# A change to a kernel

A Trainium2 kernel in raw Bass. Each change is traced through the code before it is run; then its result is given, and at the end why.

## The inputs

From the reference program:

~~~python
kernel_name = 'mk_audio_tower_d1_tok_audfeat512_r4_d1804e'
~~~

The reference program's inputs, by name, type and shape:

~~~text
x: float32 [32, 750, 128]
L0_tok_q_w: float32 [128, 128]
L0_tok_q_b: float32 [128]
L0_tok_k_w: float32 [128, 128]
L0_tok_k_b: float32 [128]
L0_tok_v_w: float32 [128, 128]
L0_tok_v_b: float32 [128]
L0_tok_o_w: float32 [128, 128]
L0_tok_o_b: float32 [128]
L0_tok_ln1_g: float32 [128]
L0_tok_ln1_b: float32 [128]
L0_tok_f1_w: float32 [128, 512]
L0_tok_f1_b: float32 [512]
L0_tok_f2_w: float32 [512, 128]
L0_tok_f2_b: float32 [128]
L0_tok_ln2_g: float32 [128]
L0_tok_ln2_b: float32 [128]
L0_tok_conv_w: float32 [128, 128, 3]
L0_tok_conv_b: float32 [128]
L0_attn_norm_w: float32 [128]
L0_attn_W_in: float32 [128, 256]
L0_attn_conv_w: float32 [128, 1, 4]
L0_attn_conv_b: float32 [128]
L0_attn_W_dt: float32 [128, 128]
L0_attn_b_dt: float32 [128]
L0_attn_W_B: float32 [128, 32]
L0_attn_W_C: float32 [128, 32]
L0_attn_W_out: float32 [128, 128]
L0_attn_log_A: float32 [128]
L0_attn_D_param: float32 [128]
L0_attn_W_ffn1: float32 [128, 256]
L0_attn_W_ffn2: float32 [256, 128]
L0_attn_W_merge: float32 [256, 128]
L0_ffn_switch_w: float32 [16, 128]
L0_ffn_switch_b: float32 [16]
L0_ffn_expert_w: float32 [16, 128, 128]
L0_ffn_expert_b: float32 [16, 128]
~~~

## The kernel

This version passes the check below. Parts that the changes do not touch are left out, as marked.

~~~python
from contextlib import ExitStack
import numpy as np
import concourse.bass as bass
from concourse import mybir
F32 = mybir.dt.float32
BF16 = mybir.dt.bfloat16
ALU = mybir.AluOpType
ACT = mybir.ActivationFunctionType
AX = mybir.AxisListType
B, L, D = 32, 750, 128
H, HD = 8, 16
LC, NL = 125, 6
# ... lines 13 to 18 left out
T, NT = 375, 3
DS = 32
E = 16
CAP = int(1.2 * B * T / E)
R = B * H
RG = R // 128
BIG = 16.0
VECS = ["q_b", "k_b", "v_b", "o_b", "ln1_g", "ln1_b", "f2_b", "ln2_g", "ln2_b", "conv_b",
        "norm_w", "aconv_b", "b_dt", "log_A", "D_param"]
F1B = len(VECS)
ACW = F1B + NF
# ... lines 30 to 32 left out
def later(count):
    return not isinstance(count, int) or count > 0
class Steps:
    def __init__(self, clip, per_clip, before=0):
# ... lines 37 to 42 left out
def build(nc, x, w, out):
    ctx = ExitStack()
    with ctx:
# ... lines 46 to 53 left out
        ps = ctx.enter_context(nc.psum_tensor("ps", [128, 8, 512], F32))
# ... lines 55 to 79 left out
        ew_t = sb("ew_t", [128, E * 128])
# ... lines 81 to 109 left out
        with nc.Block() as block:
# ... lines 111 to 130 left out
            def _(pool):
                chain = [0]
                def made(ins):
                    ins.then_inc(s_const, 1)
# ... lines 135 to 202 left out
            def _(dve):
# ... lines 204 to 210 left out
                for k in range(4):
                    dve.tensor_copy(ew_t[:, 512 * k:512 * k + 512], ps[:, 4 + k, :]).then_inc(s_copied, 1)
# ... lines 213 to 225 left out
        with ExitStack() as part, nc.Block() as block:
# ... lines 227 to 239 left out
            def _(sp):
                def load(j, k):
                    if later(j - 1):
# ... lines 243 to 251 left out
                with sp.Fori(1, B // 2) as i:
# ... lines 253 to 255 left out
                for k in range(2):
                    store(B - 2 + k, k)
                for k in range(2):
                    sp.wait_ge(s_no[k], 16 * (B // 2))
            @block.tensor
            def _(pe):
                def turn_x(j, k, i):
                    pe.wait_ge(s_in[k], 16 * i + 16)
                    if later(j):
# ... lines 265 to 269 left out
                def queries(j, k):
                    pe.wait_ge(s_xc, j + 1)
                    if later(j):
# ... lines 273 to 276 left out
                def norms(j, k):
                    pe.wait_ge(s_sq, j + 1)
                    if later(j):
# ... lines 280 to 293 left out
                with pe.Fori(1, B // 2 - 1) as i:
                    pair(i)
                pair(B // 2 - 1, more=False)
            @block.scalar
            def _(act):
                def pair(i):
                    for k in range(2):
                        act.wait_ge(s_q, 2 * i + k + 1)
                        if later(2 * i + k - 1):
# ... lines 303 to 305 left out
                with act.Fori(1, B // 2) as i:
                    pair(i)
            @block.vector
            def _(dve):
                def copy_x(j, k):
                    dve.wait_ge(s_xt, j + 1)
                    if later(j - 1):
                        dve.wait_ge(s_q, j - 1)
                    dve.tensor_copy(xt[:, k], ps[:, 0:2, 0:LH]).then_inc(s_xc, 1)
                def copy_norms(j, k, i):
                    dve.wait_ge(s_n, j + 1)
                    if later(16 * i):
# ... lines 318 to 327 left out
                with dve.Fori(1, B // 2 - 1) as i:
                    pair(i)
                pair(B // 2 - 1, more=False)
        with ExitStack() as part, nc.Block() as block:
            work = part.enter_context(nc.sbuf_tensor("k_work", [128, RG, L], F32))
            mask = part.enter_context(nc.sbuf_tensor("k_mask", [128, RG, L], F32))
            count = part.enter_context(nc.sbuf_tensor("k_count", [128, RG, L], F32))
# ... lines 335 to 354 left out
            def _(dve):
                dve.wait_ge(s_l, 16)
                def find(i, g):
                    if later(i):
# ... lines 359 to 412 left out
def layers(nc, part, v):
    ps, ident, center, mean, vec = v["ps"], v["ident"], v["center"], v["mean"], v["vec"]
# ... lines 415 to 417 left out
    sw_t, ew_t, eb, sb_row, neg_a = (v[n] for n in ("sw_t", "ew_t", "eb", "sb_row", "neg_a"))
# ... lines 419 to 451 left out
    ff = sb("ff", [128, NF, 2, LH])
    fused = sb("fused", [128, L + 2])
    pooled = sb("pooled", [128, T])
    part_rows = ff[0:LC, :, :, :].rearrange("p k n l -> p (k n l)")[:, 0:2048].rearrange("p (s e d) -> p s e d", s=2, e=8)
# ... lines 456 to 471 left out
    sct = sb("sct", [LC, NT, 128])
    bt = sb("bt", [DS, T])
    ct = sb("ct", [DS, T])
    gm = sb("gm", [LC, NT, T])
    hn = sb("hn", [128, T])
    xf = sb("xf", [128, T])
    lg = sb("lg", [LC, NT, E])
    ex = sb("ex", [LC, NT, E])
    key = sb("key", [LC, NT, E])
    oh = sb("oh", [LC, NT, E])
    oh16 = sb("oh16", [LC, NT, E], BF16)
    cnt = sb("cnt", [LC, NT, E])
    m3 = sb("m3", [LC, 8, NT])
    wgt = sb("wgt", [LC, NT, E])
# ... lines 486 to 488 left out
    acc = sb("acc", [LC, NT, 128])
    def sems(names):
        return {n: sem(n) for n in names.split()}
    sA = sems("""x_loaded x_turned xt_ready mean_ready k_done qv_done means_done kt_ready q_ready v_ready qb_ready
        mv_ready mo_done mo_ready place_ready pick_ready gathered blk_ready scored max_ready prob_ready
        prob_turned probt_dve probt_act av_done ablk_ready z_done z_ready z_parts z_res z_part2 place_loaded
        spread_ready spread_done ao_ready x_kept res_ready a_dve pool_seen zeroed""")
    sB = sems("""center1 cen1 squared1 var1 rstd1 hid1 f1_done ff_act ff_dve center2 cen2 squared2 var2 rstd2
        hid2 fused_ready conv_done pooled_ready h_ready b_dve b_act""")
    sC = sems("""c_center c_squared c_var c_rstd u_ready xn_ready xs_done z_proj xp_ready th_z sz_ready g_done g_ready
# ... lines 499 to 505 stand in the diff
        while q < QC * (c + 1):
            h = q // KTOP
            n = min(KTOP * (h + 1), QC * (c + 1)) - q
            runs.append((c, q - QC * c, n, h))
            q += n
    def turns(turn, eng, extra=0):
        turn(0, None, None)
        turn(1, 0, None)
        turn(2, 1, 0)
        with eng.Fori(3, B - 1) as i:
            turn(i, i - 1, i - 2)
        turn(B - 1, B - 2, B - 3, more=False)
        turn(None, B - 1, B - 2)
        turn(None, None, B - 1)
    with nc.Block() as block:
        @block.sync
        def _(sp):
            def load_x(a):
                if later(a):
# ... lines 525 to 527 left out
            def load_places(a):
                if later(a):
# ... lines 530 to 534 left out
            def turn(a, b, c, more=True):
                if a is not None and more:
                    load_x(a + 1)
                    load_places(a + 1)
                if c is not None:
                    sp.wait_ge(sC["rows_ready"], NT * c + NT)
                    sp.dma_start(out[bass.ds(c, 1)].rearrange("a (c p) d -> p (a c) d", p=LC), acc[:, :, :])\
                      .then_inc(sC["stored"], 16)
# ... lines 543 to 545 left out
            sp.wait_ge(sC["stored"], 16 * B)
        @block.gpsimd
        def _(pool):
            for one in (blk, fused, xp, run):
                pool.memset(one[:, :], 0.0).then_inc(sA["zeroed"], 1)
            def picks(a):
                pool.wait_ge(sA["place_ready"], a + 1)
                if later(a):
# ... lines 554 to 557 left out
                    for h in range(H):
                        last = pool.tensor_scalar(pick[:, c, KTOP * h:KTOP * h + KTOP], kept_iota[0:LC, :],
                                                  place[:, c, h:h + 1], None, ALU.is_equal)
                    last.then_inc(sA["pick_ready"], 1)
            def keep_x(a):
                pool.wait_ge(sA["xt_ready"], a + 1)
                if later(a):
                    pool.wait_ge(sB["center1"], a)
                if not isinstance(a, int):
                    pool.sem_inc(sA["pool_seen"], 1)
# ... lines 568 to 574 stand in the diff
                pool.wait_ge(sC["c_pool"], steps.next())
                pool.tensor_tensor(rows[:, 0, :], rows[:, 0, :], rows[:, 1, :], ALU.add).then_inc(sC["summed"], 1)
                pool.wait_ge(sC["summed"], NT * c + k + 1)
                pool.wait_ge(sC["acc_ready"], NT * c + k + 1)
                pool.tensor_tensor(acc[:, k, :], acc[:, k, :], rows[:, 0, :], ALU.add).then_inc(sC["rows_ready"], 1)
            def turn(a, b, c, more=True):
                if a is not None:
                    keep_x(a)
                if a is not None and more:
                    picks(a + 1)
                if c is not None:
                    steps = Steps(c, 2 * NT)
                    for k in range(NT):
# ... lines 588 to 592 left out
        def _(pe):
            pe.wait_ge(sA["zeroed"], 4)
            def turn_x(a):
                pe.wait_ge(sA["x_loaded"], 16 * a + 16)
                if later(a):
# ... lines 598 to 602 left out
            def keys(a):
                pe.wait_ge(sA["xt_ready"], a + 1)
                if later(a):
# ... lines 606 to 634 left out
            def scores(a, c):
                if c == 0:
                    pe.wait_ge(sA["blk_ready"], a + 1)
                else:
                    pe.wait_ge(sA["prob_ready"], NC * a + c)
                for n in range(2):
                    last = pe.matmul(ps[0:QC, n, 0:LH], blk[:, QC * c:QC * c + QC], kt[:, n, :],
                                     start=True, stop=True)
                last.then_inc(sA["scored"], 1)
            def turn_probs(a, c):
                pe.wait_ge(sA["prob_ready"], NC * a + c + 1)
                if c == 0:
                    pe.wait_ge(sA["mo_ready"], a + 1)
                    if later(2 * a - 2):
                        pe.wait_ge(sC["g_ready"], 2 * a - 2)
                else:
                    pe.wait_ge(sA["probt_dve"], NC * a + c)
                    pe.wait_ge(sA["probt_act"], NC * a + c)
                for m in range(NL):
                    last = pe.transpose(ps[0:LC, 2 + m // 3, QC * (m % 3):QC * (m % 3) + QC],
                                        prob[:, c % 2, LC * m:LC * m + LC], ident[0:QC, 0:QC])
                last.then_inc(sA["prob_turned"], 1)
# ... lines 657 to 669 left out
                                     ablk[:, QC * c:QC * c + QC], wo[:, :], start=True, stop=True)
                last.then_inc(sA["z_done"], 1)
            def spread_rows(a, n):
                pe.wait_ge(sA["spread_ready"], NC * a + NC)
                pe.wait_ge(sA["z_parts"], 2 * a + 2)
                pe.wait_ge(sA["z_part2"], a + 1)
                for k in range(3):
                    for c in range(NC):
                        last = pe.matmul(ps[:, 2 + n, 0:LH], zpart[k][:, c, :], spread[:, c, LH * n:LH * n + LH],
                                         start=(k == 0 and c == 0), stop=(k == 2 and c == NC - 1))
# ... lines 680 to 685 stand in the diff
                for n in range(2):
                    last = pe.matmul(ps[:, 4 + n, 0:LH], center[:, :], res[:, n, :], start=True, stop=True)
                last.then_inc(sB["center1"], 1)
            def variance(b, k):
                pe.wait_ge(sB[f"cen{k}"], b + 1)
                pe.wait_ge(sB[f"squared{k}"], b + 1)
                for n in range(2):
                    last = pe.matmul(ps[:, 4 + n, 0:LH], mean[:, :], bsq[:, n, :], start=True, stop=True)
                last.then_inc(sB[f"var{k}"], 1)
            def widen(b, k):
                if k == 0:
                    pe.wait_ge(sB["hid1"], b + 1)
                else:
                    pe.wait_ge(sB["ff_act"], NF * b + k)
                    pe.wait_ge(sB["ff_dve"], NF * b + k)
                for n in range(2):
                    last = pe.matmul(ps[:, 4 + n, 0:LH], f1w[:, 128 * k:128 * k + 128], hid[:, n, :],
                                     start=True, stop=True)
                last.then_inc(sB["f1_done"], 1)
# ... lines 705 to 715 left out
                a, m = ((0, LH + 1), (LH + 1, LH - 1))[n]
                for k in range(3):
                    last = pe.matmul(ps[:, 4 + n, 0:m], cw[:, k, :], fused[:, a + k:a + k + m],
                                     start=(k == 0), stop=(k == 2))
                last.then_inc(sB["conv_done"], 1)
            def product(bank, lhs, rhs, done=None, rows=128, start=True, stop=True):
                last = pe.matmul(ps[0:rows, bank, 0:T], lhs, rhs, start=start, stop=stop)
                if done:
                    last.then_inc(sC[done], 1)
            def c_center(c, k):
# ... lines 726 to 733 stand in the diff
                    product(6, center[:, :], hn[:, :], "c_center")
            def c_variance(c, k):
                pe.wait_ge(sC["c_squared"], 3 * c + k + 1)
                product(7, mean[:, :], csq[:, :], "c_var")
            def project(c):
                pe.wait_ge(sC["xn_ready"], c + 1)
                product(6, w_in[:, 0:128], xn[:, :], "xs_done")
                product(7, w_in[:, 128:256], xn[:, :], "z_proj")
            def c_widen(a, c):
                if a is None:
                    pe.wait_ge(sA["ao_ready"], B)
                else:
                    pe.wait_ge(sA["v_ready"], a + 1)
                    pe.wait_ge(sA["mo_ready"], a + 1)
                for k in range(2):
                    product(2 + k, ffn1[:, 128 * k:128 * k + 128], xn[:, :], "g_done")
            def time_steps(c):
                pe.wait_ge(sC["xs_ready"], c + 1)
                pe.wait_ge(sC["sz_ready"], c + 1)
                product(6, w_dt[:, :], xs, "dt_done")
                product(7, w_bc[:, :], xs, "bc_done", rows=2 * DS)
# ... lines 755 to 763 left out
            def turn_scaled(c):
                pe.wait_ge(sC["gm_ready"], c + 1)
                pe.wait_ge(sC["scl_ready"], c + 1)
                for k in range(NT):
                    last = pe.transpose(ps[0:LC, 6, 128 * k:128 * k + 128], dtx[:, LC * k:LC * k + LC], ident[:, :])
                last.then_inc(sC["scl_turned"], 1)
            def scan_sum(c):
                pe.wait_ge(sC["sct_ready"], c + 1)
                for k in range(NT):
                    last = pe.matmul(ps[:, 7, LC * k:T], sct[:, k, :], gm[:, k, LC * k:T], start=(k == 0),
                                     stop=(k == NT - 1), skip_group_check=True)
# ... lines 775 to 780 left out
            def logits(c):
                pe.wait_ge(sC["xf_ready"], c + 1)
                pe.wait_ge(sC["c_rstd"], 3 * c + 3)
                for k in range(NT):
                    last = pe.matmul(ps[0:LC, 7, 384 + E * k:384 + E * k + E], xf[:, LC * k:LC * k + LC], sw_t[:, :],
                                     start=True, stop=True)
                last.then_inc(sC["logit_done"], 1)
                for k in range(NT):
                    last = pe.matmul(ps[0:LC, 6, 128 * k:128 * k + 128], xf[:, LC * k:LC * k + LC], ident[:, :],
                                     start=True, stop=True)
                last.then_inc(sC["own_done"], 1)
            def counts(c):
                pe.wait_ge(sC["oh_ready"], c + 1)
                for k in range(NT + 1):
                    for m in range(min(k + 1, NT)):
                        last = pe.matmul(ps[0:LC, 7, 384 + E * k:384 + E * k + E],
                                         (causal16 if m == k else ones16)[:, :], oh16[:, m, :],
                                         start=(m == 0), stop=(m == min(k, NT - 1)))
                last.then_inc(sC["cnt_done"], 1)
            def turn_weights(c):
                pe.wait_ge(sC["wgt_ready"], c + 1)
                for k in range(NT):
                    last = pe.transpose(ps[0:E, 7, LC * k:LC * k + LC], wgt[:, k, :], ident[0:LC, 0:LC])
                last.then_inc(sC["wt_done"], 1)
            def own_rows(c):
                pe.wait_ge(sC["wt_ready"], c + 1)
                for k in range(NT):
                    at = slice(LC * k, LC * k + LC)
# ... lines 809 to 825 stand in the diff
                if C: c_center(c, 0)
                if Bb: center1(b)
                if A: keys(a)
                if C: c_variance(c, 0)
# ... lines 830 to 859 stand in the diff
                if C: c_variance(c, 2)
                if A: turn_probs(a, 9)
                if C: logits(c)
                if A: attend(a)
                if C: counts(c)
                if A: attend_out(a)
                if Bb: conv(b, 0)
# ... lines 867 to 878 stand in the diff
        def _(act):
            act.wait_ge(sA["zeroed"], 4)
            A_SETS = "natural_log_exp_and_others", "gelu_and_others"
            def copy_x(a):
                act.wait_ge(sA["x_turned"], a + 1)
                if later(a):
                    act.wait_ge(sA["x_kept"], a)
                act.activation(xt[:, :, :], ps[:, 0:2, 0:LH], ACT.Copy).then_inc(sA["xt_ready"], 1)
            def copy_keys(a):
# ... lines 888 to 894 left out
            def exps(a, c):
                act.wait_ge(sA["max_ready"], NC * a + c + 1)
                if c >= 2:
                    act.wait_ge(sA["prob_turned"], NC * a + c - 1)
                act.activation(prob[:, c % 2, :].rearrange("p (n l) -> p n l", n=2), ps[0:QC, 0:2, 0:LH],
                               ACT.Exp, bias=nmax[:, c:c + 1], accum_out=den[:, c:c + 1])\
                   .then_inc(sA["prob_ready"], 1)
            def copy_probs(a, c):
                act.wait_ge(sA["prob_turned"], NC * a + c + 1)
                act.activation(probt[:, 3:6, QC * c:QC * c + QC],
                               ps[0:LC, 3, 0:3 * QC].rearrange("p (c q) -> p c q", c=3), ACT.Copy)\
                   .then_inc(sA["probt_act"], 1)
# ... lines 907 to 912 left out
            def attention_out(a):
                act.wait_ge(sA["spread_done"], a + 1)
                if later(a):
# ... lines 916 to 928 left out
            def rectify(b, k):
                act.wait_ge(sB["f1_done"], NF * b + k + 1)
                if k == 0 and later(NT * (b - 1)):
                    act.wait_ge(sC["rows_ready"], NT * (b - 1))
                act.activation(ff[:, k, 0], ps[:, 4, 0:LH], ACT.Relu, bias=vec[:, F1B + k:F1B + k + 1])\
                   .then_inc(sB["ff_act"], 1)
            def pool_out(b):
                act.wait_ge(sB["pooled_ready"], b + 1)
                if later(b):
# ... lines 938 to 946 left out
            def c_deviation(c, k, steps):
                act.wait_ge(sC["c_var"], 3 * c + k + 1)
                act.activation(csq[:, :], ps[:, 7, 0:T], ACT.Ln, bias=(eps6 if k == 1 else eps5)[:, 0:1])\
                   .then_inc(sC["c_act"], 1)
                act.wait_ge(sC["c_act"], steps.next())
                act.activation(csq[:, :], csq[:, :], ACT.Exp, scale=-0.5).then_inc(sC["c_rstd"], 1)
            def gates(c):
                act.wait_ge(sC["xs_done"], c + 1)
                act.activation(xp[:, 3:T + 3], ps[:, 6, 0:T], ACT.Copy).then_inc(sC["xp_ready"], 1)
                act.preload_act_table_set("gelu_and_others")
                for k in range(2):
                    act.wait_ge(sC["g_done"], 2 * c + k + 1)
                    act.activation(g[:, k, :], ps[:, 2 + k, 0:T], ACT.Gelu).then_inc(sC["g_ready"], 1)
                act.wait_ge(sC["z_proj"], c + 1)
                act.activation(sz, ps[:, 7, 0:T], ACT.Tanh, scale=0.5).then_inc(sC["th_z"], 1)
                act.wait_ge(sC["c_ready"], c + 1)
                act.activation(xs, c_[:, :], ACT.Tanh, scale=0.5).then_inc(sC["th_c"], 1)
                act.preload_act_table_set("natural_log_exp_and_others")
            def softplus(c):
                act.wait_ge(sC["dt_done"], c + 1)
                act.activation(ee_ep[:, :], ps[:, 6, 0:T], ACT.Abs, bias=col("b_dt")).then_inc(sC["abs_ready"], 1)
                act.wait_ge(sC["abs_ready"], c + 1)
                act.activation(ee_ep[:, :], ee_ep[:, :], ACT.Exp, scale=-1.0).then_inc(sC["e_ready"], 1)
                act.wait_ge(sC["bc_done"], c + 1)
                act.activation(bt[:, :], ps[0:DS, 7, 0:T], ACT.Copy).then_inc(sC["bt_ready"], 1)
                act.activation(ct[:, :], ps[DS:2 * DS, 7, 0:T], ACT.Copy).then_inc(sC["ct_ready"], 1)
            def logarithm(c):
                act.wait_ge(sC["w1_ready"], c + 1)
                act.activation(lw_la[:, :], w1_cum[:, :], ACT.Ln).then_inc(sC["lw_ready"], 1)
            def decays(c):
                act.wait_ge(sC["cum_ready"], c + 1)
                act.activation(t2_en[:, :], w1_cum[:, :], ACT.Exp, scale=-1.0).then_inc(sC["en_ready"], 1)
                act.activation(ee_ep[:, :], w1_cum[:, :], ACT.Exp).then_inc(sC["ep_ready"], 1)
            def copy_scaled(c):
                act.wait_ge(sC["scl_turned"], c + 1)
                act.activation(sct[:, :, :], ps[0:LC, 6, 0:384].rearrange("p (c d) -> p c d", c=NT), ACT.Copy)\
                   .then_inc(sC["sct_ready"], 1)
            def route_exp(c):
                act.wait_ge(sC["lg_ready"], c + 1)
                act.activation(ex[:, :, :], lg[:, :, :], ACT.Exp).then_inc(sC["ex_ready"], 1)
            def copy_weights(c):
                act.wait_ge(sC["wt_done"], c + 1)
                act.activation(wt[:, :], ps[0:E, 7, 0:T], ACT.Copy).then_inc(sC["wt_ready"], 1)
            def experts(b, c, k):
                act.wait_ge(sC["wgt_ready"], c + 1)
                act.wait_ge(sB["center2"], B if b is None else b + 1)
                if k == 2:
                    act.wait_ge(sC["rows_ready"], NT * c + 1)
                for n in range(2):
# ... lines 996 to 1004 stand in the diff
                   .then_inc(sC["base_ready"], 1)
            def turn(a, b, c, more=True):
                A, Bb, C = a is not None, b is not None, c is not None
                act.preload_act_table_set("natural_log_exp_and_others")
                bsteps = Steps(b, 2) if Bb else None
                csteps = Steps(c, 3) if C else None
                if C: c_square(c, 0)
                if Bb: squares(b, 1)
                if A: copy_keys(a)
                if C: c_deviation(c, 0, csteps)
# ... lines 1015 to 1037 stand in the diff
                if A: copy_probs(a, 7)
                if C: c_square(c, 2)
                if A: exps(a, 9); copy_probs(a, 8)
                if C: c_deviation(c, 2, csteps)
# ... lines 1042 to 1049 stand in the diff
                if C: experts(b, c, 0)
                if A: attention_out(a)
                if A and more: copy_x(a + 1)
                if C: experts(b, c, 1)
                if C: experts(b, c, 2)
                for steps in (bsteps, csteps):
                    if steps:
                        steps.end()
            copy_x(0)
            turns(turn, act)
        @block.vector
        def _(dve):
            dve.wait_ge(sA["zeroed"], 4)
            def copy_places(a):
                if later(NL * a):
# ... lines 1065 to 1094 left out
            def row_max(a, c):
                dve.wait_ge(sA["scored"], NC * a + c + 1)
                dve.tensor_reduce(nmax[:, c:c + 1], ps[0:QC, 0:2, 0:LH], AX.XY, ALU.max, negate=True)\
                   .then_inc(sA["max_ready"], 1)
            def copy_probs(a, c):
                dve.wait_ge(sA["prob_turned"], NC * a + c + 1)
                dve.tensor_copy(probt[:, 0:3, QC * c:QC * c + QC],
                                ps[0:LC, 2, 0:3 * QC].rearrange("p (c q) -> p c q", c=3))\
                   .then_inc(sA["probt_dve"], 1)
            def spread_chunk(a, c):
                if c == 0:
                    dve.wait_ge(sA["place_loaded"], 16 * len(runs) * (a + 1))
                dve.tensor_scalar(spread[:, c, :], spread[:, c, :], place_of[0:QC, c:c + 1], None,
                                  ALU.is_equal).then_inc(sA["spread_ready"], 1)
# ... lines 1109 to 1129 left out
            def residual(a):
                dve.wait_ge(sA["ao_ready"], a + 1)
                dve.wait_ge(sA["x_kept"], a + 1)
                dve.tensor_tensor(res[:, :, :], res[:, :, :], ao[:, :, :], ALU.add).then_inc(sA["res_ready"], 1)
            def normed(b, k, scale, bias, steps):
                dve.wait_ge(sB[f"rstd{k}"], b + 1)
                if k == 2:
                    dve.wait_ge(sB["center2"], b + 1)
                dve.tensor_tensor(hid[:, :, :], cen[:, :, :], bsq[:, :, :], ALU.mult)\
                   .then_inc(sB["b_dve"], 1)
                dve.wait_ge(sB["b_dve"], steps.next())
                dve.tensor_scalar(hid[:, :, :], hid[:, :, :], col(scale), col(bias), ALU.mult, ALU.add)\
                   .then_inc(sB[f"hid{k}"], 1)
            def rectify(b, k):
                dve.wait_ge(sB["f1_done"], NF * b + k + 1)
                if k == 0 and later(NT * (b - 1)):
                    dve.wait_ge(sC["rows_ready"], NT * (b - 1))
                dve.tensor_scalar(ff[:, k, 1], ps[:, 5, 0:LH], vec[:, F1B + k:F1B + k + 1], 0.0,
                                  ALU.add, ALU.max).then_inc(sB["ff_dve"], 1)
            def fuse(b):
                dve.wait_ge(sB["hid2"], b + 1)
                dve.tensor_tensor(fused[:, 1:L + 1].rearrange("p (n l) -> p n l", n=2), hid[:, :, :], ao[:, :, :],
                                  ALU.add).then_inc(sB["fused_ready"], 1)
            def pool_half(b, n, steps):
# ... lines 1154 to 1156 left out
                ins = dve.tensor_reduce(pooled[:, at:at + w],
                                        ps[:, 4 + n, 0:2 * w].rearrange("p (t two) -> p t two", two=2),
                                        AX.X, ALU.max)
                if n == 0:
                    ins.then_inc(sB["b_dve"], 1)
                    dve.wait_ge(sB["b_dve"], steps.next())
                else:
                    ins.then_inc(sB["pooled_ready"], 1)
# ... lines 1165 to 1171 left out
            def depthwise(c, steps):
                dve.wait_ge(sC["xp_ready"], c + 1)
                dve.tensor_scalar(c_[:, :], xp[:, 0:T], vec[:, ACW:ACW + 1], col("aconv_b"), ALU.mult, ALU.add)\
                   .then_inc(sC["c_dve"], 1)
                dve.wait_ge(sC["c_dve"], steps.next())
                for k in (1, 2, 3):
                    ins = dve.scalar_tensor_tensor(out=c_[:, :], in0=xp[:, k:k + T], scalar=vec[:, ACW + k:ACW + k + 1],
                                                   in1=c_[:, :], op0=ALU.mult, op1=ALU.add)
                    if k < 3:
                        ins.then_inc(sC["c_dve"], 1)
                        dve.wait_ge(sC["c_dve"], steps.next())
                    else:
                        ins.then_inc(sC["c_ready"], 1)
            def silus(c, steps):
                dve.wait_ge(sC["th_z"], c + 1)
                dve.tensor_scalar(sz, sz, 0.5, 0.5, ALU.mult, ALU.add).then_inc(sC["c_dve"], 1)
                dve.wait_ge(sC["c_dve"], steps.next())
                dve.tensor_tensor(sz, sz, ps[:, 7, 0:T], ALU.mult).then_inc(sC["sz_ready"], 1)
                dve.wait_ge(sC["th_c"], c + 1)
                dve.tensor_scalar(xs, xs, 0.5, 0.5, ALU.mult, ALU.add).then_inc(sC["c_dve"], 1)
                dve.wait_ge(sC["c_dve"], steps.next())
                dve.tensor_tensor(xs, xs, c_[:, :], ALU.mult).then_inc(sC["xs_ready"], 1)
            def softplus(c, steps):
                dve.wait_ge(sC["abs_ready"], c + 1)
                dve.tensor_scalar(dt[:, :], ps[:, 6, 0:T], col("b_dt"), 0.0, ALU.add, ALU.max).then_inc(sC["dt_max"], 1)
                dve.wait_ge(sC["e_ready"], c + 1)
                dve.scalar_tensor_tensor(out=t1_y[:, :], in0=ee_ep[:, :], scalar=SMALL_E, in1=ee_ep[:, :],
# ... lines 1199 to 1204 stand in the diff
                dve.tensor_tensor(t2_en[:, :], t2_en[:, :], ee_ep[:, :], ALU.mult).then_inc(sC["c_dve"], 1)
                dve.wait_ge(sC["c_dve"], steps.next())
                dve.wait_ge(sC["w1_ready"], c + 1)
                dve.scalar_tensor_tensor(out=t1_y[:, :], in0=w1_cum[:, :], scalar=-1.0, in1=ee_ep[:, :],
                                         op0=ALU.add, op1=ALU.subtract).then_inc(sC["c_dve"], 1)
                dve.wait_ge(sC["c_dve"], steps.next())
                dve.scalar_tensor_tensor(out=t1_y[:, :], in0=t2_en[:, :], scalar=1.0, in1=t1_y[:, :],
                                         op0=ALU.add, op1=ALU.mult).then_inc(sC["c_dve"], 1)
                dve.wait_ge(sC["c_dve"], steps.next())
                dve.wait_ge(sC["dt_max"], c + 1)
                dve.tensor_tensor(dt[:, :], dt[:, :], t1_y[:, :], ALU.subtract).then_inc(sC["c_dve"], 1)
                dve.wait_ge(sC["c_dve"], steps.next())
            def decays(c, steps):
                dve.wait_ge(sC["lw_ready"], c + 1)
                dve.scalar_tensor_tensor(out=lw_la[:, :], in0=w1_cum[:, :], scalar=1.0, in1=lw_la[:, :],
                                         op0=ALU.is_gt, op1=ALU.mult).then_inc(sC["c_dve"], 1)
                dve.wait_ge(sC["c_dve"], steps.next())
                dve.tensor_tensor(dt[:, :], dt[:, :], lw_la[:, :], ALU.add).then_inc(sC["c_dve"], 1)
                dve.wait_ge(sC["c_dve"], steps.next())
                dve.tensor_scalar(lw_la[:, :], dt[:, :], neg_a[:, 0:1], -20.0, ALU.mult, ALU.max)\
                   .then_inc(sC["c_dve"], 1)
# ... lines 1226 to 1231 stand in the diff
                dve.wait_ge(sC["c_dve"], steps.next())
            def mask_gram(c):
                dve.wait_ge(sC["gram_done"], c + 1)
                for k, (bank, at) in enumerate(((6, 0), (7, 0), (7, T - LC))):
                    n = T - LC * k
                    last = dve.tensor_tensor(gm[:, k, LC * k:T], ps[0:LC, bank, at:at + n], causal[:, 0:n], ALU.mult)
                last.then_inc(sC["gm_ready"], 1)
            def scaled(c):
                dve.wait_ge(sC["en_ready"], c + 1)
                dve.tensor_tensor(dtx[:, :], dtx[:, :], t2_en[:, :], ALU.mult).then_inc(sC["scl_ready"], 1)
# ... lines 1242 to 1244 left out
                dve.tensor_tensor(t1_y[:, :], ee_ep[:, :], ps[:, 7, 0:T], ALU.mult).then_inc(sC["c_dve"], 1)
# ... lines 1246 to 1252 left out
                dve.tensor_tensor(hn[:, :], ps[:, 6, 0:T], u[:, :], ALU.add).then_inc(sC["c_dve"], 1)
                dve.wait_ge(sC["c_dve"], steps.next())
                dve.tensor_tensor(hn[:, :], hn[:, :], hb[:, :], ALU.add).then_inc(sC["hn_ready"], 1)
            def c_normed3(c):
                dve.wait_ge(sC["c_rstd"], 3 * c + 3)
                dve.tensor_tensor(xf[:, :], ps[:, 6, 0:T], csq[:, :], ALU.mult).then_inc(sC["xf_ready"], 1)
            def by_expert(column):
                return column.broadcast_to([LC, NT, E])
            negmax, total, inv, top, p_top, pos, kept, passed = (m3[:, k, :] for k in range(8))
            def route(c, steps):
                dve.wait_ge(sC["logit_done"], c + 1)
                dve.tensor_tensor(lg[:, :, :], ps[0:LC, 7, 384:384 + NT * E].rearrange("p (c e) -> p c e", c=NT),
                                  by_expert(sb_row[0:LC, None, :]), ALU.add).then_inc(sC["c_dve"], 1)
                dve.wait_ge(sC["c_dve"], steps.next())
                dve.tensor_reduce(negmax, lg[:, :, :], AX.X, ALU.max, negate=True).then_inc(sC["c_dve"], 1)
# ... lines 1268 to 1272 left out
                dve.tensor_reduce(top, ex[:, :, :], AX.X, ALU.max).then_inc(sC["c_dve"], 1)
# ... lines 1274 to 1280 left out
                dve.tensor_reduce(pos, key[:, :, :], AX.X, ALU.max).then_inc(sC["c_dve"], 1)
# ... lines 1282 to 1286 left out
                dve.tensor_reduce(total, ex[:, :, :], AX.X, ALU.add).then_inc(sC["c_dve"], 1)
# ... lines 1288 to 1290 left out
                dve.tensor_tensor(p_top, top, inv, ALU.mult).then_inc(sC["c_dve"], 1)
                dve.wait_ge(sC["c_dve"], steps.next())
            def queue(c, steps):
                dve.wait_ge(sC["cnt_done"], c + 1)
                dve.tensor_tensor(cnt[:, :, :], ps[0:LC, 7, 384:384 + NT * E].rearrange("p (c e) -> p c e", c=NT),
                                  by_expert(run[:, None, :]), ALU.add).then_inc(sC["c_dve"], 1)
                dve.wait_ge(sC["c_dve"], steps.next())
                dve.tensor_tensor(run[:, :], run[:, :], ps[0:LC, 7, 384 + NT * E:384 + NT * E + E], ALU.add)\
                   .then_inc(sC["c_dve"], 1)
                dve.wait_ge(sC["c_dve"], steps.next())
                dve.tensor_tensor(cnt[:, :, :], cnt[:, :, :], oh[:, :, :], ALU.mult).then_inc(sC["c_dve"], 1)
                dve.wait_ge(sC["c_dve"], steps.next())
                dve.tensor_reduce(pos, cnt[:, :, :], AX.X, ALU.add).then_inc(sC["c_dve"], 1)
                dve.wait_ge(sC["c_dve"], steps.next())
                dve.tensor_scalar(kept, pos, float(CAP), None, ALU.is_le).then_inc(sC["c_dve"], 1)
                dve.wait_ge(sC["c_dve"], steps.next())
                dve.tensor_tensor(kept, kept, p_top, ALU.mult).then_inc(sC["c_dve"], 1)
                dve.wait_ge(sC["c_dve"], steps.next())
                dve.tensor_tensor(wgt[:, :, :], oh[:, :, :], by_expert(m3[:, 6, :, None]), ALU.mult)\
                   .then_inc(sC["wgt_ready"], 1)
                dve.tensor_tensor(passed, p_top, kept, ALU.subtract).then_inc(sC["c_dve"], 1)
                dve.wait_ge(sC["c_dve"], steps.next())
            def own_rows(c, steps):
                dve.wait_ge(sC["own_done"], c + 1)
                if later(16 * c):
                    dve.wait_ge(sC["stored"], 16 * c)
                for k in range(NT):
# ... lines 1318 to 1323 stand in the diff
                   .then_inc(sC["c_dve"], 1)
                dve.wait_ge(sC["c_dve"], steps.next())
                dve.wait_ge(sC["wgt_ready"], c + 1)
            def experts(c, k, steps):
                for n in range(2):
# ... lines 1329 to 1343 stand in the diff
                bsteps = Steps(b, 3) if Bb else None
                csteps = Steps(c, 55) if C else None
# ... lines 1346 to 1372 stand in the diff
                if A: row_max(a, 8); copy_probs(a, 7); spread_chunk(a, 8)
# ... lines 1374 to 1394 stand in the diff
                        steps.end()
            copy_places(0)
            take_mean(0, Steps(0, 3))
            turns(turn, dve)
_NAMES = {"q_w": "tok", "q_b": "tok", "k_w": "tok", "k_b": "tok", "v_w": "tok", "v_b": "tok", "o_w": "tok",
          "o_b": "tok", "ln1_g": "tok", "ln1_b": "tok", "f1_w": "tok", "f1_b": "tok", "f2_w": "tok",
          "f2_b": "tok", "ln2_g": "tok", "ln2_b": "tok", "conv_w": "tok", "conv_b": "tok",
          "norm_w": "attn", "W_in": "attn", "W_dt": "attn", "b_dt": "attn", "W_B": "attn",
          "W_C": "attn", "W_out": "attn", "log_A": "attn", "D_param": "attn", "W_ffn1": "attn",
# ... lines 1404 to 1408 left out
def kernel(**inputs):
# ... lines 1410 to 1419 left out
    out = nc.dram_tensor("out_0", (B, T, D), _mybir.dt.float32, kind="ExternalOutput").ap()
# ... lines 1421 to 1423 left out
~~~

## The check

Each version is built for the chip and then run in the instruction-level simulator with its race detector on. The run must end, and the outputs must be finite and agree with the reference within bounds. A version can fail by a data race, a semaphore race, a deadlock, NaN or inf, wrong values, a read of memory that it has not written, or a refusal by the build. The simulator fills memory that was never written with NaN and refuses most reads of bytes that still belong to an earlier tile. The race detector takes semaphore waits and drains, with what follows from them, as order. Queue order serves between TensorE's matmuls and transposes, except in the row-tile case below; on another engine it does not order a compute instruction's write after an earlier compute instruction's read, whatever the distance. It also counts as data races, when nothing orders them, two engines on one PSUM bank and 32-partition quadrant, reads included; two matmuls from different row tiles of one tiling mode into one bank and quadrant; and two Pool instructions in which different Q7 cores both read or both write the same 16 partitions, the cores being counted from each operand's start partition. A wait on an engine's compute instruction covers its earlier compute instructions. Most reads of SBUF or PSUM bytes last written under another tensor's name are refused, padding included.

## Change 1, to the kernel above

~~~diff
--- before.py
+++ after.py
@@ -499,7 +499,7 @@
         c_ready th_c xs_ready dt_done abs_ready e_ready dt_max w1_ready lw_ready cum_ready en_ready ep_ready bc_done
         bt_ready ct_ready gram_done gm_ready scl_ready scl_turned sct_ready y_done y_ready tail_done hn_ready
         xf_ready logit_done lg_ready ex_ready oh_ready cnt_done wgt_ready wt_done wt_ready own_done base_done
-        base_ready own_ready exp_done bank6_read bank7_read weighted summed c_pool acc_ready rows_ready c_dve c_act stored""")
+        base_ready own_ready exp_done even_read odd_read weighted summed c_pool acc_ready rows_ready c_dve c_act stored""")
     runs = []
     for c in range(NC // 2):
         q = QC * c
@@ -568,7 +568,7 @@
                 pool.tensor_copy(res[:, :, :], xt[:, :, :]).then_inc(sA["x_kept"], 1)
             def sum_rows(c, k, steps):
                 rows = part_rows[:, k % 2]
-                pool.wait_ge(sC["bank7_read"], 6 * c + 2 * k + 2)
+                pool.wait_ge(sC["odd_read"], 6 * c + 2 * k + 2)
                 pool.tensor_tensor(rows[:, 0:4, :], rows[:, 0:4, :], rows[:, 4:8, :], ALU.add).then_inc(sC["c_pool"], 1)
                 pool.wait_ge(sC["c_pool"], steps.next())
                 pool.tensor_tensor(rows[:, 0:2, :], rows[:, 0:2, :], rows[:, 2:4, :], ALU.add).then_inc(sC["c_pool"], 1)
@@ -680,6 +680,9 @@
                 if n == 1:
                     last.then_inc(sA["spread_done"], 1)
             def center1(b):
+                if later(6 * (b - 1)):
+                    pe.wait_ge(sC["even_read"], 6 * (b - 1))
+                    pe.wait_ge(sC["odd_read"], 6 * (b - 1))
                 pe.wait_ge(sA["res_ready"], b + 1)
                 if later(b):
                     pe.wait_ge(sB["pooled_ready"], b)
@@ -726,8 +729,8 @@
                 if k == 0:
                     pe.wait_ge(sB["h_ready"], c + 1)
                     if later(6 * c):
-                        pe.wait_ge(sC["bank6_read"], 6 * c)
-                        pe.wait_ge(sC["bank7_read"], 6 * c)
+                        pe.wait_ge(sC["even_read"], 6 * c)
+                        pe.wait_ge(sC["odd_read"], 6 * c)
                     product(6, center[:, :], hb[:, :], "c_center")
                 else:
                     pe.wait_ge(sC["hn_ready"], c + 1)
@@ -809,17 +812,19 @@
                     pe.matmul(ps[0:LC, 7, 128 * k:128 * k + 128], hn[:, at], ident[:, :], start=True, stop=False)
                     last = pe.matmul(ps[0:LC, 7, 128 * k:128 * k + 128], wt[:, at], eb[:, :], start=False, stop=True)
                 last.then_inc(sC["base_done"], 1)
-            def experts(c, k):
+            def experts(b, c, k):
                 for n in range(4):
                     if k == 0 and n == 0:
+                        pe.wait_ge(sB["pooled_ready"], B if b is None else b + 1)
+                    elif k == 0 and n == 2:
                         pe.wait_ge(sC["own_ready"], c + 1)
-                    elif k == 0 and n == 1:
+                    elif k == 0 and n == 3:
                         pe.wait_ge(sC["base_ready"], c + 1)
-                    elif n % 2 == 0:
-                        pe.wait_ge(sC["bank6_read"], 6 * c + 2 * k + n // 2)
-                    else:
-                        pe.wait_ge(sC["bank7_read"], 6 * c + 2 * k + n // 2)
-                    pe.matmul(ps[0:LC, 6 + n % 2, :], xf[:, LC * k:LC * k + LC], ew_t[:, 512 * n:512 * n + 512],
+                    elif k > 0 and n % 2 == 0:
+                        pe.wait_ge(sC["even_read"], 6 * c + 2 * k - 1 + n // 2)
+                    elif k > 0:
+                        pe.wait_ge(sC["odd_read"], 6 * c + 2 * k - 1 + n // 2)
+                    pe.matmul(ps[0:LC, 4 + n, :], xf[:, LC * k:LC * k + LC], ew_t[:, 512 * n:512 * n + 512],
                               start=True, stop=True).then_inc(sC["exp_done"], 1)
             def turn(a, b, c, more=True):
                 A, Bb, C = a is not None, b is not None, c is not None
@@ -830,30 +835,31 @@
                 if A: queries_values(a)
                 if C: c_variance(c, 1)
                 if A: mean_out(a)
+                if C: project(c)
+                if C: c_widen(a, c)
                 if Bb: variance(b, 1)
                 if A: gather(a)
-                if C: project(c)
-                if C: c_widen(a, c)
                 if A: scores(a, 0)
+                if C: time_steps(c)
+                if A: scores(a, 1)
                 if Bb: widen(b, 0)
-                if A: scores(a, 1); turn_probs(a, 0)
+                if A: turn_probs(a, 0)
+                if A: scores(a, 2); turn_probs(a, 1)
                 if Bb: widen(b, 1)
-                if C: time_steps(c)
-                if A: scores(a, 2); turn_probs(a, 1)
-                if Bb: widen(b, 2)
                 if A: scores(a, 3); turn_probs(a, 2)
                 if C: gram(c)
                 if A: scores(a, 4); turn_probs(a, 3)
-                if Bb: widen(b, 3)
+                if Bb: widen(b, 2)
                 if A: scores(a, 5); turn_probs(a, 4)
                 if C: turn_scaled(c)
                 if A: scores(a, 6); turn_probs(a, 5)
+                if Bb: widen(b, 3)
                 if C: scan_sum(c)
+                if A: scores(a, 7); turn_probs(a, 6)
                 if Bb: narrow(b, 0)
-                if A: scores(a, 7); turn_probs(a, 6)
                 if C: block_out(c)
+                if A: scores(a, 8); turn_probs(a, 7)
                 if Bb: narrow(b, 1)
-                if A: scores(a, 8); turn_probs(a, 7)
                 if C: c_center(c, 1)
                 if A: scores(a, 9); turn_probs(a, 8)
                 if Bb: variance(b, 2)
@@ -867,12 +873,12 @@
                 if C: turn_weights(c)
                 if Bb: conv(b, 1)
                 if C: own_rows(c)
-                if C: experts(c, 0)
+                if C: experts(b, c, 0)
                 if A: spread_rows(a, 0)
                 if A: spread_rows(a, 1)
                 if A and more: turn_x(a + 1)
-                if C: experts(c, 1)
-                if C: experts(c, 2)
+                if C: experts(b, c, 1)
+                if C: experts(b, c, 2)
             turn_x(0)
             turns(turn, pe)
         @block.scalar
@@ -996,9 +1002,9 @@
                     act.wait_ge(sC["exp_done"], 12 * c + 4 * k + 2 * n + 2)
                     for j in range(4):
                         e = 8 * n + 4 + j
-                        last = act.activation(part_rows[:, k % 2, 4 * n + j, :], ps[0:LC, 7, 128 * j:128 * j + 128],
+                        last = act.activation(part_rows[:, k % 2, 4 * n + j, :], ps[0:LC, 5 + 2 * n, 128 * j:128 * j + 128],
                                               ACT.Copy, scale=wgt[:, k, e:e + 1])
-                    last.then_inc(sC["bank7_read"], 1)
+                    last.then_inc(sC["odd_read"], 1)
             def copy_base(c):
                 act.wait_ge(sC["base_done"], c + 1)
                 act.activation(base[:, :, :], ps[0:LC, 7, 0:384].rearrange("p (c d) -> p c d", c=NT), ACT.Copy)\
@@ -1015,23 +1021,23 @@
                 if C: c_square(c, 1)
                 if A: copy_queries(a)
                 if C: c_deviation(c, 1, csteps)
+                if C: gates(c)
                 if Bb: deviation(b, 1, bsteps)
-                if C: gates(c)
                 if A: exps(a, 0)
+                if C: softplus(c)
+                if A: exps(a, 1); copy_probs(a, 0)
                 if Bb: rectify(b, 0)
-                if A: exps(a, 1); copy_probs(a, 0)
+                if C: logarithm(c)
+                if A: exps(a, 2); copy_probs(a, 1)
                 if Bb: rectify(b, 1)
-                if C: softplus(c)
-                if A: exps(a, 2); copy_probs(a, 1)
-                if Bb: rectify(b, 2)
-                if C: logarithm(c)
                 if A: exps(a, 3); copy_probs(a, 2)
                 if C: decays(c)
                 if A: exps(a, 4); copy_probs(a, 3)
-                if Bb: rectify(b, 3)
+                if Bb: rectify(b, 2)
                 if A: exps(a, 5); copy_probs(a, 4)
                 if C: copy_scaled(c)
                 if A: exps(a, 6); copy_probs(a, 5)
+                if Bb: rectify(b, 3)
                 if A: exps(a, 7); copy_probs(a, 6)
                 if A: exps(a, 8)
                 if Bb: squares(b, 2)
@@ -1042,8 +1048,8 @@
                 if A: copy_probs(a, 9)
                 if Bb: deviation(b, 2, bsteps)
                 if C: route_exp(c)
+                if C: copy_weights(c)
                 if A: z_high(a)
-                if C: copy_weights(c)
                 if A: z_middle(a)
                 if C: copy_base(c)
                 if Bb: pool_out(b)
@@ -1199,6 +1205,7 @@
                                          op0=ALU.is_ge, op1=ALU.mult).then_inc(sC["c_dve"], 1)
                 dve.wait_ge(sC["c_dve"], steps.next())
                 dve.tensor_scalar(w1_cum[:, :], t1_y[:, :], 1.0, None, ALU.add).then_inc(sC["w1_ready"], 1)
+            def softplus2(c, steps):
                 dve.tensor_scalar(t2_en[:, :], ee_ep[:, :], 1.0 / 3, -0.5, ALU.mult, ALU.add)\
                    .then_inc(sC["c_dve"], 1)
                 dve.wait_ge(sC["c_dve"], steps.next())
@@ -1226,6 +1233,7 @@
                 dve.wait_ge(sC["c_dve"], steps.next())
                 dve.tensor_scalar(lw_la[:, :], lw_la[:, :], 20.0, None, ALU.min).then_inc(sC["c_dve"], 1)
                 dve.wait_ge(sC["c_dve"], steps.next())
+            def decays2(c, steps):
                 dve.tensor_tensor_scan(w1_cum[:, :], ones[:, 0:1].broadcast_to([128, T]), lw_la[:, :], 0.0, ALU.mult, ALU.add)\
                    .then_inc(sC["cum_ready"], 1)
                 dve.tensor_tensor(dtx[:, :], dt[:, :], xs, ALU.mult).then_inc(sC["c_dve"], 1)
@@ -1318,6 +1326,7 @@
                     ins = dve.tensor_scalar(acc[:, k, :], ps[0:LC, 6, 128 * k:128 * k + 128], passed[:, k:k + 1], None,
                                             ALU.mult)
                 ins.then_inc(sC["own_ready"], 1)
+            def base_rows(c, steps):
                 dve.wait_ge(sC["own_ready"], c + 1)
                 dve.wait_ge(sC["base_ready"], c + 1)
                 dve.tensor_tensor(acc[:, :, :], acc[:, :, :], base[:, :, :], ALU.add)\
@@ -1329,15 +1338,15 @@
                     dve.wait_ge(sC["exp_done"], 12 * c + 4 * k + 2 * n + 1)
                     for j in range(4):
                         e = 8 * n + j
-                        ins = dve.scalar_tensor_tensor(out=acc[:, k, :], in0=ps[0:LC, 6, 128 * j:128 * j + 128],
+                        ins = dve.scalar_tensor_tensor(out=acc[:, k, :], in0=ps[0:LC, 4 + 2 * n, 128 * j:128 * j + 128],
                                                        scalar=wgt[:, k, e:e + 1], in1=acc[:, k, :],
                                                        op0=ALU.mult, op1=ALU.add)
                         if j < 3:
                             ins.then_inc(sC["c_dve"], 1)
                             dve.wait_ge(sC["c_dve"], steps.next())
                         else:
-                            ins.then_inc(sC["bank6_read"], 1)
-                            dve.wait_ge(sC["bank6_read"], 6 * c + 2 * k + n + 1)
+                            ins.then_inc(sC["even_read"], 1)
+                            dve.wait_ge(sC["even_read"], 6 * c + 2 * k + n + 1)
                 dve.sem_inc(sC["acc_ready"], 1)
             def turn(a, b, c, more=True):
                 A, Bb, C = a is not None, b is not None, c is not None
@@ -1346,27 +1355,29 @@
                 if C: c_normed(c)
                 if A: copy_values(a); means(a)
                 if C: c_normed2(c)
+                if C: depthwise(c, csteps)
+                if C: silus(c, csteps)
                 if A: block_queries(a)
                 if Bb: normed(b, 1, "ln1_g", "ln1_b", bsteps)
-                if C: depthwise(c, csteps)
-                if C: silus(c, csteps)
                 if A: row_max(a, 0)
                 if A and more: copy_places(a + 1)
+                if A: spread_chunk(a, 0)
+                if C: softplus(c, csteps)
+                if A: row_max(a, 1); copy_probs(a, 0)
                 if Bb: rectify(b, 0)
-                if A: row_max(a, 1); copy_probs(a, 0)
+                if C: softplus2(c, csteps)
+                if A: row_max(a, 2); copy_probs(a, 1); spread_chunk(a, 1)
                 if Bb: rectify(b, 1)
-                if C: softplus(c, csteps)
-                if A: row_max(a, 2); copy_probs(a, 1)
+                if C: decays(c, csteps)
+                if A: row_max(a, 3); copy_probs(a, 2); spread_chunk(a, 2)
+                if C: decays2(c, csteps)
+                if A: row_max(a, 4); copy_probs(a, 3); spread_chunk(a, 3)
                 if Bb: rectify(b, 2)
-                if C: decays(c, csteps)
-                if A: row_max(a, 3); copy_probs(a, 2); spread_chunk(a, 0); spread_chunk(a, 1)
                 if C: mask_gram(c)
                 if C: scaled(c)
-                if A: row_max(a, 4); copy_probs(a, 3)
-                if Bb: rectify(b, 3)
-                if A: spread_chunk(a, 2); spread_chunk(a, 3)
                 if A: row_max(a, 5); copy_probs(a, 4); spread_chunk(a, 4); spread_chunk(a, 5)
                 if A: row_max(a, 6); copy_probs(a, 5); spread_chunk(a, 6)
+                if Bb: rectify(b, 3)
                 if C: scan_out(c, csteps)
                 if A: row_max(a, 7); copy_probs(a, 6); spread_chunk(a, 7)
                 if C: block_out(c, csteps)
@@ -1374,21 +1385,23 @@
                 if A: row_max(a, 9); copy_probs(a, 8); spread_chunk(a, 9)
                 if C: c_normed3(c)
                 if A: copy_probs(a, 9)
+                if Bb: normed(b, 2, "ln2_g", "ln2_b", bsteps)
                 if C: route(c, csteps)
-                if Bb: normed(b, 2, "ln2_g", "ln2_b", bsteps); fuse(b)
                 if C: route2(c, csteps)
                 if A: block_rows(a, Steps(a, 3, before=2))
+                if Bb: fuse(b)
                 if C: queue(c, csteps)
+                if C: own_rows(c, csteps)
                 if A: z_rows(a)
                 if Bb: pool_half(b, 0, bsteps)
                 if A: z_rest(a)
                 if Bb: pool_half(b, 1, bsteps)
+                if C: base_rows(c, csteps)
                 if A: z_low(a)
-                if C: own_rows(c, csteps)
                 if C: experts(c, 0, csteps)
+                if A: residual(a)
                 if A and more: take_mean(a + 1, Steps(a + 1, 3))
                 if C: experts(c, 1, csteps)
-                if A: residual(a)
                 if C: experts(c, 2, csteps)
                 for steps in (bsteps, csteps):
                     if steps:
~~~

### Trace

1. Hunks in order.
 - `bank6_read`/`bank7_read` become `even_read`/`odd_read`; Pool `sum_rows` uses the new name.
 - PE `center1` gains two waits at 6*(b-1); `c_center` waits are renamed.
 - PE `experts(b, c, k)` writes banks 4 to 7 instead of 6 and 7, with new waits.
 - PE turn: `project`/`c_widen` move before `variance(b,1)`/`gather`; `time_steps`, `widen`, `narrow` move.
 - ACT `experts` reads bank 5+2n; `gates`, `softplus`, `rectify`, `copy_weights` move.
 - DVE `softplus`, `decays`, `own_rows` are split; `experts` reads bank 4+2n; turn order changes, including `spread_chunk`, `normed(b,2)`, `fuse`, `residual`.

2. Expert data. PE chunk n holds experts 4n to 4n+3 and lands in bank 4+n. DVE n=0 waits `12*c + 4*k + 1` and reads bank 4 with e=0..3. DVE n=1 waits +3 and reads bank 6 with e=8..11. ACT n=0 waits +2 and reads bank 5 with e=4..7. ACT n=1 waits +4 and reads bank 7 with e=12..15. All four match.

3. Bank reuse inside a clip, c=0. For k=1, n=0 (bank 4) waits even_read 1, which is DVE's bank-4 read of k=0; n=2 (bank 6) waits 2. For n=1 and n=3, odd_read 1 and 2 are ACT's reads of banks 5 and 7. For k=2 the values are 3 and 4. For c=5, k=1 they are 31 and 32, with 30 left by clips 0 to 4. Each wait names the right read.

4. Does k=0 overwrite live data? Banks 4 and 5 last hold `conv(b, 0)` and `conv(b, 1)`. `pooled_ready` rises at `pool_half(b, 1)`, which is after `pool_half(b, 0)` on the same engine, so b+1 covers both DVE reads. n=1 follows n=0 in the PE queue, so it inherits that wait. Bank 6 waits `own_ready` (n=2) and bank 7 waits `base_ready` (n=3). With b None the wait is B. The new matmuls have K=128 like conv, so no other row tile enters banks 4 or 5.

5. Return of banks 4 and 5 to the b stage. `center1(b)` in a turn with c=b-1 follows experts of clip b-2, whose total is 6(b-1). The wait is exactly that. For b=0 and b=1 `later` is false, and no expert has run. In the register loop the guard is always true. The bank conflict closes on `pe.wait_ge(sC["even_read"], 6 * (b - 1))` and its odd twin.

6. `part_rows` shares bytes with `ff`. ACT experts still wait `center2`, and k=2 waits `rows_ready` 3c+1; `rectify(b,0)` waits NT*(b-1). Pool's `odd_read` 6c+2k+2 means both ACT halves of block k; `acc_ready` covers DVE. No change in meaning.

7. `gates` and `silus` against the moved PE calls. PE: `project`, `c_widen`, `variance(b,1)`, `gather`. ACT: `gates`, then `deviation(b,1)`. DVE: `depthwise`, `silus`, `block_queries`, `normed(b,1)`. `gates` needs `g_done` before `th_z`, and `c_widen` needs `v_ready` and `mo_ready`. Could `mo_ready` come from DVE's `block_queries`, now behind `silus`? That would be a ring: silus, th_z, g_done, mo_ready, block_queries. The line that increments `mo_ready` is left out; `means(a)` stands before `silus` and may hold it. The printed lines do not show the ring.

8. `c_widen` now precedes `gather`; gather's bank is left out. In the passing order `c_widen` followed `gather` with no wait on its reader, as did `project` in 6 and 7 and, from the b side, `widen` follows only later. A gather result in 2 or 3 would have been overwritten unordered there, so banks 2 and 3 are not gather's.

9. Middle of the turn. `time_steps` after `scores(a,0)` needs `xs_ready` and `sz_ready`, both before `row_max(a,0)` on DVE. ACT `softplus` and DVE `softplus` both sit between round 0 and round 1. `widen(b,0)` needs `hid1`, before row_max 0. Each `widen(b,k)` needs rectify k-1: rectify 0 follows copy_probs 0, and PE reaches widen 1 after `turn_probs(a,1)`; rectify 1 follows copy_probs 1, widen 2 follows turn_probs 3; rectify 2 follows copy_probs 3, widen 3 follows turn_probs 5; rectify 3 follows copy_probs 5 on both engines, narrow 0 follows turn_probs 6. No ring.

10. State-space chain. `logarithm` waits `w1_ready` from DVE `softplus`, earlier than row_max 1. ACT `decays` after copy_probs 2 waits `cum_ready` from `decays2` after DVE copy_probs 2. ACT's overwrite of `ee_ep` and `t2_en` comes after `cum_ready`, later on DVE than `softplus2`'s reads. `gram` comes after turn_probs 2, `turn_scaled` after turn_probs 4, with `mask_gram` and `scaled` before row_max 5. `scan_sum` precedes scores 7 and DVE `scan_out` precedes row_max 7. PE `block_out` precedes scores 8, as does DVE's before row_max 8. The step counts keep their order through the splits: each half still ends with its own waits.

11. `spread_chunk(a,0)` is earlier but still waits `place_loaded`; those loads are issued in the previous turn, before SP's store wait.

12. Turn tail. ACT `squares(b,2)` after `exps(a,8)` needs narrow 1, which PE issues after scores 8 and turn_probs 7; neither needs copy_probs 7. `deviation(b,2)` precedes `route_exp`, and DVE `normed(b,2)` precedes `route`. `fuse` follows `block_rows`, and PE's attend precedes `conv`. `copy_weights` needs `queue`, before DVE's `z_rows`. `own_rows` needs `own_done` from `logits`, and `passed` is closed by `queue`'s last wait. `base_rows` needs `copy_base`, after `z_middle`; `z_rest` is earlier on DVE. PE then reaches `spread_rows` after experts 0, ACT `attention_out` likewise, and `residual` follows DVE experts 0. No cycle in the printed waits.

13. Forecast: the riskiest new access is the bank 4 and 5 write by experts, closed by `pooled_ready` at the front and the `center1` waits at the back. The remaining doubt is the unprinted producer of `mo_ready`, which could make a hang. A pass is expected.

Verdict before the run: it passes the check (chance of passing: 77 in 100).

### Result

The version failed with a data race.

~~~text
RaceCondition: Single-core race (core 0)
WRITE(ff) without proper synchronization with prior op READ(ff) which is Pool instruction #2000, but this WRITE is only synchronized with Pool instructions through #1992.
Prior Instruction I-1166 :  PL TensorTensor wait:S[acc_ready]>=93 out=[dt.float32@acc_set+256:[[384, 125], [1, 128]]] in=[dt.float32@acc_set+256:[[384, 125], [1, 128]], dt.float32@ff_set:[[3000, 125], [1, 128]]] op=AluOpType.add  update:S[rows_ready]++1
Current Instruction I-4328 : ACT Activation wait:S[exp_done]>=374 out=[dt.float32@ff_set:[[3000, 125], [1, 128]]] in=[dt.float32@ps_set+2560:[[4096, 125], [1, 128]], 0, dt.float32@wgt_set+4:[[48, 125], [1, 1]], 0] func=ActivationFunctionType.Copy 
~~~

## Trying a fix

The prior read is Pool's last add of `sum_rows`: `acc_ready` 93 gives c = 30, k = 2, slot 0. The current write is ACT `experts`: `exp_done` 374 = 12*31 + 2 gives c = 31, k = 0, n = 0, slot 0 again. In earlier turns `rectify(b, 0)` waits `rows_ready` 3*c first, but with b None it does not run. The order then came through DVE `own_rows`, which waits `stored` 16*c, and PE's `own_ready` wait before the first expert matmul. The change moved that wait to n == 2, so the count 374 covers only matmuls behind `pooled_ready`. ACT needs `rows_ready` 93 itself. Waiting in `experts` at k == 0 keeps the early matmuls and also covers slot 1; k == 2 already has its own wait.

~~~diff
--- before.py
+++ after.py
@@ -997,4 +997,6 @@
                 act.wait_ge(sC["wgt_ready"], c + 1)
                 act.wait_ge(sB["center2"], B if b is None else b + 1)
+                if k == 0 and later(NT * c):
+                    act.wait_ge(sC["rows_ready"], NT * c)
                 if k == 2:
                     act.wait_ge(sC["rows_ready"], NT * c + 1)
~~~

`rows_ready` reaches NT*c with Pool's last read of clip c-1, so the write follows it; k = 1 in slot 1 is covered by queue position after that wait. Pool's additions for clip c need `odd_read` from this same ACT block, so no increment can race with the wait. Clip c-1's sums need nothing later from ACT, so no ring forms. The report came in the last clip, which leaves little room for a hidden fault. Chance of passing: 90 in 100.

The patched version passed the check.

The pass confirms the wait on `rows_ready` at `NT * c`: the patch cures the race and keeps the whole of change 1, though nothing was run on a chip. In turns with a b clip it adds no order, since `rectify(b, 0)` has already waited for that count. In the last turn it gives up the overlap of ACT's first expert writes with Pool's remaining sums of clip 30. The printed lines show no second place to mend.

## Why change 1 failed

A count orders only what its producer did or waited for before raising it. Before the change, `exp_done` in the last turn implied `own_ready`, hence `stored`, hence Pool's finish; a write that no longer inherits this needs the order by another path, here by its own wait. The message names the unordered pair; the lost chain is read from the printed lines. The Trainium skill's overview calls unsynchronised access by independent engines a real hazard, so a chip could sum wrong bytes (not run).

The trace in hindsight. Step 6 went wrong. It noted "`rectify(b,0)` waits NT*(b-1)" and closed with "No change in meaning", without running the last turn, `turn(None, None, B - 1)`, where `if Bb` skips `rectify`. It also treated the waits of ACT's `experts` as unchanged, although what their `exp_done` count implied had changed.

Step 4 quoted the move of `own_ready` to n=2 but asked only about PSUM banks, never which SBUF accesses had relied on it. The printed `own_rows`, SP `turn` and `turns` lines show the lost chain.

Step 8's inference about `gather` is also unsound: `c_widen` opens with waits on `v_ready` and `mo_ready`, so the old order was not shown to be unordered. Step 10's "each half still ends with its own waits" is false of `softplus`: its first half now ends at the increment of `w1_ready`, and the wait for it stands in `softplus2`. That slip did no harm here. The riskiest access named in step 13 was not the fault, and the `mo_ready` ring it left in doubt is not a hang in the patched version, which keeps that order.

To carry over. When a wait moves to a later instruction of its engine, follow what earlier completion counts used to imply for other engines' buffers, and test it in the last pipeline turn, where the other stages and their waits are absent.
